# A change to a kernel

A Trainium2 kernel in raw Bass. Each change is traced through the code before it is run; then its result is given, and at the end why.

## The inputs

From the reference program:

~~~python
kernel_name = 'mk_conv_attn_hybrid_d2_conv_nhwc256_r4_432037'
~~~

The reference program's inputs, by name, type and shape:

~~~text
x: float32 [4, 16, 16, 64]
L0_conv_offset_w: float32 [3, 3, 64, 27]
L0_conv_offset_b: float32 [1, 1, 1, 27]
L0_conv_dcn_weight: float32 [64, 64, 3, 3]
L1_attn_w_qkv: float32 [768, 64]
L1_attn_w_out: float32 [64, 256]
L1_attn_b_out: float32 [64]
L1_attn_w1: float32 [256, 64]
L1_attn_wv: float32 [256, 64]
L1_attn_w2: float32 [64, 256]
L1_attn_ln1_g: float32 [64]
L1_attn_ln1_b: float32 [64]
L1_attn_ln2_g: float32 [64]
L1_attn_ln2_b: float32 [64]
L1_ffn_U_i: float32 [64, 64]
L1_ffn_V_i: float32 [64, 64]
L1_ffn_b_i: float32 [64]
L1_ffn_U_f: float32 [64, 64]
L1_ffn_V_f: float32 [64, 64]
L1_ffn_b_f: float32 [64]
L1_ffn_U_c: float32 [64, 64]
L1_ffn_V_c: float32 [64, 64]
L1_ffn_b_c: float32 [64]
L1_ffn_U_o: float32 [64, 64]
L1_ffn_V_o: float32 [64, 64]
L1_ffn_b_o: float32 [64]
~~~

## The kernel

This version passes the check below. Parts that the changes do not touch are left out, as marked.

~~~python
from contextlib import ExitStack
import numpy as np
import concourse.bass as bass
from concourse import mybir
F32 = mybir.dt.float32
BF16 = mybir.dt.bfloat16
ALU = mybir.AluOpType
ACT = mybir.ActivationFunctionType
AX = mybir.AxisListType
P = 128
B, SIDE, C = 4, 16, 64
N = SIDE * SIDE
TAPS = 9
OFFS = 3 * TAPS
OFFS2 = 2 * OFFS
ZC = TAPS * C // 2
HALVES = N // P
NHEADS, HD = 8, 32
HG = NHEADS * HD // P
HPG = NHEADS // HG
DFF = 256
FT = DFF // P
TT = 32
NT = N // TT
STEPS = TT
HC = C // 2
RING = 2 * STEPS
HATS_AT = 3
BATCH = 3
TOKENS_AT = (4, 7, 10)
CHANNELS_AT = (5, 8, 11)
KEYS_AT = (4, 7, 10)
VALUES_AT = (6, 9, 12)
SLOTS = 2 * BATCH
TURNS = 3
FIRST = -9
EXP_SHIFT = 20.0
HEADS = (11, 19)
FIRST_TILE_FROM = 18
PROJECT = 18
SUMMED = 21
WIDEN = 20
GELU = 20
PROJECTED = 19
GATED = 22
PRODUCT = 23
NARROW = 24
NARROWED = 26
STATS = (21, 26, 28)
AGGR = (22, 26, 29)
CENTRED = (24, 27)
SCALED = (25, 28, 30)
CELL_INPUT = 30
CELL_READY = 31
LEAD = 32
OUT_LAG = 2
GN_EPS = LN_EPS = 1e-5
COLS_LOAD = 4608
COLS_GROUPS = 4096
NS_STEP = 780
NS_FILL = 54
MOST = 3 * 512
COLS_EARLY = 512
NS_SCORES, NS_TURN, NS_WEIGH, NS_QUERIES = 570, 300, 320, 580
NS_PROJECT, NS_WIDEN, NS_NARROW, NS_INPUT, NS_PRELOAD, NS_STATES = 430, 545, 420, 140, 600, 210
K_ID, K_PAIR = 0, P
K_BASE = K_PAIR + P
K_GRID = K_BASE + HALVES * TAPS * 2
K_MASK = K_GRID + SIDE
K_END = K_MASK
CW_OW, CW_OB = 0, TAPS * OFFS2
CW_END = CW_OB + 1
AW_QKV, AW_OUT, AW_W1, AW_WV = 0, 768, 768 + HG * C, 768 + HG * C + DFF
AW_W2 = AW_WV + DFF
AW_BO = AW_W2 + FT * C
AW_END = AW_BO + 1
LW_V, LW_U, LW_END = 0, 3 * C, 6 * C
VEC_BO, VEC_G1, VEC_B1, VEC_G2, VEC_B2 = range(5)
def hybrid_kernel(nc, x_fm2, x_fm, conv_w, dcn_w, attn_w, lstm_w, vecs, consts, out):
    ctx = ExitStack()
    with ctx:
        def sb(name, shape, dt=F32):
            return ctx.enter_context(nc.sbuf_tensor(name, shape, dt))
        def bank(name):
            return ctx.enter_context(nc.psum_tensor(name, [P, 512], F32))
        def sem(name):
            return ctx.enter_context(nc.semaphore(name))
        X2 = sb("X2", [P, 2, N])
        X = sb("X", [C, B, N])
        CW = sb("CW", [P, CW_END])
        DW = sb("DW", [P, 2, TAPS * C])
        AW = sb("AW", [P, AW_END])
        LW = sb("LW", [C + 1, LW_END])
        VEC = sb("VEC", [P, 5, C])
        K = sb("K", [P, K_END])
        ident = K[:, K_ID:K_ID + P]
        pair = K[:, K_PAIR:K_PAIR + P]
        base = K[:, K_BASE:K_GRID].rearrange("p (h k d) -> p h k d", h=2, d=2)
        grid = K[:, K_GRID:K_GRID + SIDE]
        OW = CW[:, CW_OW:CW_OB].rearrange("p (t o) -> p t o", t=TAPS)
        OB = CW[0:OFFS2, CW_OB:CW_OB + 1]
        gstat = sb("gstat", [P, 2, 6])
        gmv = sb("gmv", [P, 2, 2])
        gsq = sb("gsq", [P, 2, 1])
        gme = sb("gme", [P, 2, 2])
        gvar = sb("gvar", [P, 2, 1])
        grs = sb("grs", [P, 2, 1])
        XN = sb("XN", [P, 2, SIDE + 2, SIDE + 2])
        XC = sb("XC", [P, 2, N])
        OM = sb("OM", [OFFS2, 2, N])
        POS = sb("POS", [P, 2, B, TAPS, HALVES])
        MK = sb("MK", [P, B, TAPS, HALVES])
        HAT = sb("HAT", [P, 2, B, TAPS, HALVES, SIDE])
        A = sb("A", [P, SLOTS, HALVES, N])
        AT = sb("AT", [P, SLOTS, 2, HALVES, P])
        Z = sb("Z", [P, 2, B, TAPS, C])
        T0F = sb("T0F", [C, B, N])
        T0 = sb("T0", [P, NT, C])
        st0 = sb("st0", [P, B, HALVES, 6])
        mv0 = sb("mv0", [P, B, HALVES, 2])
        rs0 = sb("rs0", [P, B, HALVES])
        T0T = sb("T0T", [P, B, HALVES, C])
        YT = sb("YT", [P, B, HALVES, 2, C])
        Y = sb("Y", [P, NT, C])
        YB = sb("YB", [P, NT, C])
        TB = sb("TB", [P, NT, C])
        YF = sb("YF", [P, B, N])
        KF = sb("KF", [P, HG, B, N])
        V = sb("V", [P, B, HALVES, NHEADS * HD])
        QS = sb("QS", [P, HG, B, TT])
        nmax = sb("nmax", [P, 2])
        rinv = sb("rinv", [P, 2])
        E = sb("E", [P, 2, N])
        ET = sb("ET", [P, 2, HALVES, P])
        O = sb("O", [P, HG, TT, B])
        AY = sb("AY", [P, P])
        R1 = sb("R1", [P, C])
        R2 = sb("R2", [P, C])
        X1 = sb("X1", [P, C])
        GE = sb("GE", [P, FT, P])
        FF = sb("FF", [P, FT, P])
        st = sb("st", [P, 3, 6])
        mv = sb("mv", [P, 3, 2])
        rs = sb("rs", [P, 3, 1])
        half_neg = sb("half_neg", [P, NT])
        T1 = sb("T1", [P, NT, C])
        LN3 = sb("LN3", [P, C])
        XT = sb("XT", [C + 1, NT, TT, B])
        VW = sb("VW", [P, 3, C])
        UW = sb("UW", [C + 1, 3, C])
        H = sb("H", [P, RING, B])
        SU = sb("SU", [C, B, 3])
        TO = sb("TO", [C, B])
        OUT = sb("OUT", [P, 2, C])
        FB = sb("FB", [P, 512], BF16)
        banks = [bank(f"bank{i}") for i in range(8)]
        b_misc, b_om, b_omt = banks[0], banks[1], banks[2]
        b_z = banks[3:8] + banks[0:1]
        b_at = banks[1:3] + banks[0:1]
        b_cv = banks[4:6]
        b_x, b_y, b_k = banks[3], banks[6], banks[7]
        b_c0, b_c1, b_cs, b_s0, b_s1, b_et, b_pv, b_t = banks
        b_cell = [b_c0, b_c1]
        b_s = [b_s0, b_s1]
        b_s_first = [b_s1, b_c1]
        b_et_first, b_pv_first = b_cs, b_c0
        CS = b_cs[C:P, 0:3 * B].rearrange("p (b q) -> p b q", q=3)
        TC = b_cs[C:P, 3 * B:4 * B]
        GT = b_cs[0:C, 0:3 * B].rearrange("p (b q) -> p b q", q=3)
        ld_x, ld_x1, ld_cw, ld_dw, ld_aw, ld_lw, ld_k, ld_v, zeroed, fb_zero, cs_zero = (sem(n) for n in (
            "ld_x", "ld_x1", "ld_cw", "ld_dw", "ld_aw", "ld_lw", "ld_k", "ld_v", "zeroed", "fb_zero", "cs_zero"))
        v_link = sem("v_link")
        p_link = sem("p_link")
        gn_sent, gn_avg, gn_var, gn_rs, xn_done, xc_done = (sem(n) for n in (
            "gn_sent", "gn_avg", "gn_var", "gn_rs", "xn_done", "xc_done"))
        om_mm, om_low, om_sb, omt_done, mask_act, dist, hat_abs, hat_act = (sem(n) for n in (
            "om_mm", "om_low", "om_sb", "omt_done", "mask_act", "dist", "hat_abs", "hat_act"))
# ... lines 178 to 197 left out
        GROUPS = [(b, k) for b in range(B) for k in range(TAPS)]
        UNITS = [(hg, b) for hg in range(HG) for b in range(B)]
        NU = len(UNITS)
        LAST = NT * STEPS
        def start(m):
            return m * STEPS - LEAD
        def at(g):
            return [(m, g - start(m)) for m in range(NT) if (FIRST if m else FIRST_TILE_FROM) <= g - start(m) < LEAD]
        def leaving(g):
            m, o = divmod(g - OUT_LAG, STEPS)
            return m - 1 if o == 0 and 1 <= m <= NT else None
        SCORES_AT = [-3] + [2 * u - 1 for u in range(1, NU)]
        EXP_AT = [2 * u for u in range(NU)]
        SUM_AT = [2 * u + 1 for u in range(NU)]
        TURN_AT = [2 * u + 2 for u in range(NU)]
        TURNED_AT = [2 * u + 3 for u in range(NU)]
        WEIGH_AT = [2 * u + 4 for u in range(NU)]
        def queries_at(m):
            return -6 if m == 1 else -9
        EVERY = range(start(0) + FIRST_TILE_FROM, LAST + OUT_LAG + 2)
        def unit(m, u):
            return UNITS[u] if m else (u % HG, u // HG)
        def score_bank(m, u):
            return (b_s if m else b_s_first)[u % 2]
        def sum_of(m, u):
            return score_bank(m, u)[:, N:N + 1]
        def queries_ready(m):
            return B + m
        def gate_out(m, gate, rows, cols):
            half, place = ((0, 0), (0, P), (C, 0))[gate]
            return b_cell[m % 2][half + rows.start:half + rows.stop, place + cols.start:place + cols.stop]
        @block.sync
        def _(sp):
            sp.dma_start(X2[:], x_fm2).then_inc(ld_x, 16)
            sp.dma_start(CW[:], conv_w).then_inc(ld_cw, 16)
            sp.dma_start(DW[:], dcn_w).then_inc(ld_dw, 16)
            sp.dma_start(AW[:], attn_w).then_inc(ld_aw, 16)
            sp.dma_start(VEC[:], vecs.rearrange("(o v) c -> o v c", o=1).to_broadcast([P, 5, C])).then_inc(ld_v, 16)
            for b in range(B):
                sp.wait_ge(t0_sb, b + 1)
                for q in range(P // TT):
                    sp.dma_start(T0[b:P:B, q::P // TT, :], T0T[TT * q:TT * (q + 1), b, :, :]).then_inc(t0_moved, 16)
                sp.wait_ge(y_done, b + 1)
                for q in range(P // TT):
                    sp.dma_start(Y[b:P:B, q::P // TT, :], YT[TT * q:TT * (q + 1), b, :, 0, :]).then_inc(y_moved, 16)
            for m in range(NT):
                sp.wait_ge(out_add, m + 1)
                if m >= 1:
                    sp.wait_ge(stored, 16 * m)
                sp.dma_start(out[m], OUT[:, m % 2, :]).then_inc(stored, 16)
            sp.wait_ge(stored, NT * 16)
        @block.gpsimd
        def _(pool):
            def link(ins, n=[0]):
                n[0] += 1
                ins.then_inc(p_link, 1)
                pool.wait_ge(p_link, n[0])
            nc.gpsimd.memset(XN[:], 0.0).then_inc(zeroed, 1)
            nc.gpsimd.memset(half_neg[:], -0.5).then_inc(zeroed, 1)
            nc.gpsimd.memset(H[:], 0.0).then_inc(zeroed, 1)
            nc.gpsimd.memset(VW[:], 0.0).then_inc(zeroed, 1)
            nc.gpsimd.memset(XT[:], 1.0).then_inc(zeroed, 1)
            nc.gpsimd.memset(SU[:], 1.0).then_inc(zeroed, 1)
            nc.gpsimd.memset(AY[:], 0.0).then_inc(zeroed, 1)
            pool.wait_ge(gn_var, 1)
            link(nc.gpsimd.tensor_scalar(gvar[:], gvar[:], GN_EPS, None, ALU.add))
            nc.gpsimd.tensor_tensor(grs[:, :, 0], gvar[:, :, 0], half_neg[:, 0:2], ALU.pow).then_inc(gn_rs, 1)
            pool.wait_ge(ld_lw, 16)
            for g, s in ((0, 0.5), (1, 1.0), (2, 0.5)):
                nc.gpsimd.tensor_scalar(VW[0:C, g, :], LW[0:C, LW_V + C * g:LW_V + C * (g + 1)], 0.5 * s, None,
                                        ALU.mult).then_inc(lw_done, 1)
                nc.gpsimd.tensor_scalar(UW[:, g, :], LW[:, LW_U + C * g:LW_U + C * (g + 1)], s, None,
                                        ALU.mult).then_inc(lw_done, 1)
            def first_root(b):
                pool.wait_ge(ln0_mv, b + 1)
                link(nc.gpsimd.tensor_scalar(rs0[:, b, :], mv0[:, b, :, 1], LN_EPS, None, ALU.add))
                nc.gpsimd.tensor_tensor(rs0[:, b, :], rs0[:, b, :], half_neg[:, 0:HALVES], ALU.pow).then_inc(ln0_rs, 1)
            def residuals():
                pool.wait_ge(ld_v, 16)
                pool.wait_ge(y_moved, 16 * B * P // TT)
                nc.gpsimd.tensor_tensor(YB[:], Y[:], VEC[:, VEC_BO:VEC_BO + 1, :].to_broadcast([P, NT, C]),
                                        ALU.add).then_inc(yb_done, 1)
                pool.wait_ge(t0_moved, 16 * B * P // TT)
                nc.gpsimd.tensor_tensor(TB[:], T0[:], VEC[:, VEC_B2:VEC_B2 + 1, :].to_broadcast([P, NT, C]),
                                        ALU.add).then_inc(yb_done, 1)
            def inverse_root(m, j):
                i = 3 * m + j + 1
                pool.wait_ge(t_mv, i)
                nc.gpsimd.tensor_scalar(rs[:, j, :], mv[:, j, 1:2], LN_EPS, None, ALU.add).then_inc(tp_link, 1)
                pool.wait_ge(tp_link, i)
                nc.gpsimd.tensor_tensor(rs[:, j, :], rs[:, j, :], half_neg[:, 0:1], ALU.pow).then_inc(t_rs, 1)
            def normalised(m, u):
                i = NU * m + u
                pool.wait_ge(e_inv, i + 1)
                nc.gpsimd.tensor_scalar(E[:, i % 2, :], E[:, i % 2, :], rinv[:, i % 2:i % 2 + 1], 1.0, ALU.mult, ALU.mult
                                        ).then_inc(e_norm, 1)
            for b in range(B - 1):
                first_root(b)
            normalised(0, 0)
            first_root(B - 1)
            for u in range(1, NU - 2):
                normalised(0, u)
            residuals()
            for g in EVERY:
                for m, o in at(g):
                    if m > 0 and o in SUM_AT:
                        normalised(m, SUM_AT.index(o))
                    if o in AGGR:
                        inverse_root(m, AGGR.index(o))
        @block.tensor
        def _(pe):
            def fill(cols, idle):
                while cols >= 128:
                    n = min(cols, 512)
                    nc.tensor.matmul(idle[:, 0:n], FB[:, 0:P], FB[:, 0:n], start=True, stop=True)
                    cols -= n
            pe.wait_ge(fb_zero, 1)
            fill(COLS_LOAD, banks[7])
            pe.wait_ge(ld_k, 16)
            pe.wait_ge(gn_sent, 2)
            nc.tensor.matmul(b_misc[:, 0:4], pair, gme[:].rearrange("p j s -> p (j s)"),
                             start=True, stop=True).then_inc(gn_avg, 1)
            fill(COLS_GROUPS, banks[7])
            pe.wait_ge(ld_cw, 16)
            pe.wait_ge(xn_done, 2)
            for t in range(TAPS):
                dy, dx = t // 3, t % 3
                r = slice(C * (t % 2), C * (t % 2) + OFFS2)
                mm = nc.tensor.matmul(b_om[r, :].rearrange("p (j y x) -> p j y x", j=2, y=SIDE), OW[:, t, :],
                                      XN[:, :, dy:dy + SIDE, dx:dx + SIDE], start=(t < 2), stop=(t >= TAPS - 2))
            mm.then_inc(om_mm, 1)
            def z(i):
                b, pt = divmod(i, 2)
                if i >= 3:
                    pe.wait_ge(z_sb, 2 * (i - 2))
                for m in range(2):
                    nc.tensor.matmul(b_z[2 * (i % 3) + m][:, 0:ZC],
                                     XC[:, b // 2, P * pt:P * (pt + 1)], DW[:, b % 2, ZC * m:ZC * (m + 1)],
                                     start=True, stop=True).then_inc(z_mm, 1)
            pe.wait_ge(ld_dw, 16)
            pe.wait_ge(xc_done, 2)
            z(0)
            for i in range(4):
                j, h = divmod(i, 2)
                if h == 0:
                    pe.wait_ge(om_sb, j + 1)
                mm = nc.tensor.transpose(b_omt[:, OFFS2 * i:OFFS2 * (i + 1)], OM[:, j, P * h:P * (h + 1)],
                                         ident[0:OFFS2, 0:OFFS2])
            mm.then_inc(omt_done, 1)
            for i in range(1, 2 * B):
                z(i)
            def turn(g):
                pe.wait_ge(a_done, g + 1)
                if g == 0:
                    pe.wait_ge(dist, 1)
                if g == 2:
                    pe.wait_ge(z_sb, 4 * B)
                elif g >= TURNS:
                    pe.wait_ge(at_sb, g - TURNS + 1)
                for pt in range(2):
                    for h in range(HALVES):
                        q = 2 * pt + h
                        mm = nc.tensor.transpose(b_at[g % TURNS][:, P * q:P * (q + 1)],
                                                 A[:, g % SLOTS, h, P * pt:P * (pt + 1)], ident)
                mm.then_inc(at_mm, 1)
            def gather(g):
                b, k = GROUPS[g]
                pe.wait_ge(at_sb, g + 1)
                if k == 0 and b >= 2:
                    pe.wait_ge(t0f_done, 2 * (b - 1))
                for pt in range(2):
                    mm = nc.tensor.matmul(b_cv[b % 2][C * pt:C * (pt + 1), 0:N], Z[:, pt, b, k, :],
                                          AT[:, g % SLOTS, pt, :, :], start=(k == 0), stop=(k == TAPS - 1))
                mm.then_inc(cv_mm, 1)
            def tokens(b):
                pe.wait_ge(t0f_done, 2 * (b + 1))
                if b == 0:
                    pe.wait_ge(z_sb, 4 * B)
                else:
                    pe.wait_ge(yf_done, b)
                for h in range(HALVES):
                    mm = nc.tensor.transpose(b_x[:, C * h:C * (h + 1)], T0F[:, b, P * h:P * (h + 1)], ident[0:C, 0:C])
                mm.then_inc(t0_mm, 1)
            def channels(b):
                pe.wait_ge(y_done, b + 1)
                for h in range(HALVES):
                    mm = nc.tensor.transpose(b_x[:, P * h:P * (h + 1)], YT[:, b, h, :, :].rearrange("p d c -> p (d c)"),
                                             ident)
                mm.then_inc(yt_mm, 1)
            def keys_queries(b):
# ... lines 388 to 393 left out
                for hg in range(HG):
                    r = slice(C * hg, C * (hg + 1))
                    nc.tensor.matmul((b_y, b_k)[hg][:, 0:N], AW[r, AW_QKV + 256 + P * hg:AW_QKV + 256 + P * (hg + 1)],
                                     YF[r, b, :], start=True, stop=True).then_inc(k_mm, 1)
                for hg in range(HG):
                    r = slice(C * hg, C * (hg + 1))
                    mm = nc.tensor.matmul((b_y, b_k)[hg][:, N:N + TT], AW[r, AW_QKV + P * hg:AW_QKV + P * (hg + 1)],
                                          YF[r, b, 0:TT], start=True, stop=True)
                mm.then_inc(q_mm, 1)
            def values(b):
                pe.wait_ge(k_sb, 2 * (b + 1))
                pe.wait_ge(q_done, b + 1)
                for h in range(HALVES):
                    r = slice(C * h, C * (h + 1))
                    mm = nc.tensor.matmul((b_y, b_k)[h][:, 0:256], YF[r, b, P * h:P * (h + 1)],
                                          AW[r, AW_QKV + 512:AW_QKV + 768], start=True, stop=True)
                mm.then_inc(v_mm, 1)
            def queries(m):
                pe.wait_ge(et_sb, NU * m)
                pe.wait_ge(r_done, 2 * m - 1)
                for hg in range(HG):
                    mm = nc.tensor.matmul(b_et[:, P * hg:P * (hg + 1)], AW[0:C, AW_QKV + P * hg:AW_QKV + P * (hg + 1)],
                                          YF[0:C, :, TT * m:TT * (m + 1)], start=True, stop=True)
                mm.then_inc(q_mm, 1)
            def scores(m, u):
# ... lines 419 to 431 left out
                for h in range(HPG):
                    r = slice(HD * h, HD * (h + 1))
                    mm = nc.tensor.matmul(score_bank(m, u)[r, 0:N], QS[r, hg, b, :], KF[r, hg, b, :], start=True, stop=True)
                mm.then_inc(s_mm, 1)
            def turn_probs(m, u):
# ... lines 437 to 445 left out
                for h in range(HALVES):
                    mm = nc.tensor.transpose((b_et if m else b_et_first)[:, P * h:P * (h + 1)],
                                             E[:, i % 2, P * h:P * (h + 1)], ident)
                mm.then_inc(et_mm, 1)
            def weigh(m, u):
# ... lines 451 to 459 left out
                for half in range(HALVES):
                    for h in range(HPG):
                        r = slice(HD * h, HD * (h + 1))
                        c = slice(P * hg + HD * h, P * hg + HD * (h + 1))
                        mm = nc.tensor.matmul((b_pv if m else b_pv_first)[r, P * hg + TT * b:P * hg + TT * (b + 1)],
                                              V[:, b, half, c], ET[:, i % 2, half, TT * h:TT * (h + 1)],
                                              start=(half == 0), stop=(half == HALVES - 1), skip_group_check=True)
                mm.then_inc(pv_mm, 1)
            for j in range(len(GROUPS) // BATCH + 1):
# ... lines 469 to 513 left out
            def project_turned(m, hg):
                pe.wait_ge(o_done, HG * m + hg + 1)
                if hg == 0 and m >= 1:
                    pe.wait_ge(xt_done, m)
                if hg == 0 and m >= 2:
                    pe.wait_ge(out_add, m - 1)
                mm = nc.tensor.matmul(b_t[0:C, 0:P], AW[:, AW_OUT + C * hg:AW_OUT + C * (hg + 1)],
                                      O[:, hg, :, :].rearrange("p t b -> p (t b)"), start=(hg == 0), stop=(hg == HG - 1),
                                      skip_group_check=True)
                if hg == HG - 1:
                    mm.then_inc(yf_mm, 1)
            def project(m, hg):
                pe.wait_ge(o_done, HG * m + hg + 1)
                mm = nc.tensor.matmul(b_et[:, 0:C], O[:, hg, :, :].rearrange("p t b -> p (t b)"),
                                      AW[:, AW_OUT + C * hg:AW_OUT + C * (hg + 1)], start=(hg == 0), stop=(hg == HG - 1),
                                      skip_group_check=True)
                if hg == HG - 1:
                    mm.then_inc(y_mm, 1)
            def widen(m, part):
                dst = (b_t, b_pv)[part]
                pe.wait_ge(ay_done, m + 1)
                for j in range(FT):
                    w = AW_W1 + P * (FT * part + j)
                    mm = nc.tensor.matmul(dst[:, P * j:P * (j + 1)], AW[:, w:w + P], AY[:], start=True, stop=True)
                mm.then_inc(h_mm, 1)
            def narrow(m):
                pe.wait_ge(ff_done, m + 1)
                for j in range(FT):
                    mm = nc.tensor.matmul(b_t[:, 0:C], FF[:, j, :], AW[:, AW_W2 + C * j:AW_W2 + C * (j + 1)],
                                          start=(j == 0), stop=(j == FT - 1))
                mm.then_inc(ff_mm, 1)
            def turn_input(m):
                pe.wait_ge(ln3_done, m + 1)
                nc.tensor.transpose(b_t[0:C, 0:P], LN3[:], ident).then_inc(xt_mm, 1)
            def turn_states(m):
                pe.wait_ge(h_done, STEPS * (m + 1))
                pe.wait_ge(xt_done, min(m + 2, NT))
                r = slice(STEPS * (m % 2), STEPS * (m % 2) + STEPS)
                nc.tensor.transpose(b_t[:, 0:C], H[0:C, r, :].rearrange("p s b -> p (s b)"), ident[0:C, 0:C]
                                    ).then_inc(out_mm, 1)
            def preload(m):
                pe.wait_ge(xt_done, m + 1)
                if m >= 2:
                    pe.wait_ge(gates, STEPS * (m - 1))
                    pe.wait_ge(o_gate, STEPS * (m - 1))
                else:
                    pe.wait_ge(lw_done, 6)
                    pe.wait_ge(zeroed, 7)
                for gate in range(3):
                    nc.tensor.matmul(gate_out(m, gate, slice(0, C), slice(0, P)), UW[:, gate, :],
                                     XT[:, m, :, :].rearrange("p s b -> p (s b)"), start=(gate != 1), stop=True,
                                     skip_group_check=True)
            def planned(g):
                ns = 0
                for m, o in at(g):
                    ns += NS_QUERIES * (o == queries_at(m)) + NS_SCORES * (o in SCORES_AT) + NS_WEIGH * (o in WEIGH_AT)
                    ns += NS_TURN * (o in TURN_AT) + NS_PROJECT * (o in (PROJECT, PROJECT + 1)) + NS_PROJECT // 2 * (o == PROJECT + 2)
                    ns += NS_WIDEN * (o in (WIDEN, WIDEN + 1)) + NS_NARROW * (o == NARROW)
                    ns += NS_INPUT * (o == CELL_INPUT) + NS_PRELOAD * (o == CELL_READY)
                return ns + NS_STATES * (leaving(g) is not None)
            def beside(g):
                for m, o in at(g):
# ... lines 576 to 598 left out
                    if o == NARROW:
                        narrow(m)
                if leaving(g) is not None:
                    turn_states(leaving(g))
            def gate_sums(m, s, gate):
                for r in (slice(0, HC), slice(HC, C)):
                    mm = nc.tensor.matmul(gate_out(m, gate, r, slice(B * s, B * (s + 1))), VW[0:C, gate, r],
                                          H[0:C, (STEPS * m + s - 1) % RING, :], start=False, stop=True,
                                          skip_group_check=True)
                return mm
            for g in EVERY:
# ... lines 610 to 625 left out
        def _(act):
# ... lines 627 to 630 left out
            act.wait_ge(gn_rs, 1)
            act.wait_ge(xn_done, 2)
            for j in range(2):
                nc.scalar.copy(XC[:, j, :].rearrange("p (y x) -> p y x", y=SIDE), XN[:, j, 1:SIDE + 1, 1:SIDE + 1]
                               ).then_inc(xc_done, 1)
            def z_out(i):
                b, pt = divmod(i, 2)
                for m in range(2):
                    act.wait_ge(z_mm, 2 * i + m + 1)
                    nc.scalar.copy(Z[:, pt, b, :, :].rearrange("p k f -> p (k f)")[:, ZC * m:ZC * (m + 1)],
                                   b_z[2 * (i % 3) + m][:, 0:ZC]).then_inc(z_sb, 1)
# ... lines 642 to 651 left out
            def hats_abs(b):
                v = HAT[:, :, b, :, :, :].rearrange("p d k h v -> p d (k h v)")
                act.wait_ge(dist, b + 1)
                nc.scalar.activation(v, v, ACT.Abs).then_inc(hat_abs, 1)
            def hats_relu(b):
                v = HAT[:, :, b, :, :, :].rearrange("p d k h v -> p d (k h v)")
                act.wait_ge(hat_abs, b + 1)
                nc.scalar.activation(v, v, ACT.Relu, bias=1.0, scale=-1.0).then_inc(hat_act, 1)
# ... lines 660 to 665 left out
            def tokens_out(b):
                act.wait_ge(t0_mm, b + 1)
                act.wait_ge(ln0_st, b + 1)
                nc.scalar.copy(T0T[:, b, :, :].rearrange("p h c -> p (h c)"), b_x[:, 0:P]).then_inc(t0_sb, 1)
            def channels_out(b):
                act.wait_ge(yt_mm, b + 1)
                nc.scalar.copy(YF[:, b, :], b_x[:, 0:N]).then_inc(yf_done, 1)
            def keys_out(b):
                for hg in range(HG):
                    act.wait_ge(k_mm, 2 * b + hg + 1)
                    if hg == 0:
                        act.wait_ge(q_done, b + 1)
                    nc.scalar.copy(KF[:, hg, b, :], (b_y, b_k)[hg][:, 0:N]).then_inc(k_sb, 1)
            def values_out(b):
                act.wait_ge(v_mm, b + 1)
                for h in range(HALVES):
                    nc.scalar.copy(V[:, b, h, :], (b_y, b_k)[h][:, 0:256]).then_inc(v_sb, 1)
            def exponents(m, u):
                i = NU * m + u
                act.wait_ge(s_max, i + 1)
                if i >= 2:
                    act.wait_ge(et_mm, i - 1)
                nc.scalar.activation(E[:, i % 2, :], score_bank(m, u)[:, 0:N], ACT.Sigmoid, bias=nmax[:, i % 2:i % 2 + 1],
                                     accum_out=sum_of(m, u)).then_inc(e_done, 1)
            def turned(m, u):
                i = NU * m + u
                act.wait_ge(et_mm, i + 1)
                if i >= 2:
                    act.wait_ge(pv_mm, i - 1)
                nc.scalar.copy(ET[:, i % 2, :, :].rearrange("p h q -> p (h q)"), (b_et if m else b_et_first)[:, 0:N]
                               ).then_inc(et_sb, 1)
# ... lines 697 to 724 left out
            exponents(0, 3)
            turned(0, 2)
            keys_out(3)
            exponents(0, 4)
            values_out(3)
            turned(0, 3)
            exponents(0, 5)
            turned(0, 4)
            exponents(0, 6)
            turned(0, 5)
            exponents(0, 7)
            turned(0, 6)
            turned(0, 7)
            def queries_out(m):
                act.wait_ge(q_mm, B + m)
                act.wait_ge(s_mm, NU * m)
                nc.scalar.mul(QS[:].rearrange("p g b t -> p (g b t)"), b_et[:, 0:2 * P], HD ** -0.5).then_inc(q_done, 1)
            def gelu(m):
                act.wait_ge(h_mm, 2 * m + 1)
                ge = GE[:].rearrange("p j q -> p (j q)")
                nc.scalar.activation(ge, b_t[:, 0:FT * P], ACT.Erf, scale=2 ** -0.5).then_inc(ge_done, 1)
            act.wait_ge(zeroed, 7)
            for g in EVERY:
                if 0 <= g < LAST:
                    m, s = divmod(g, STEPS)
                    act.wait_ge(ig_mm, g + 1)
                    nc.scalar.activation(GT[:, :, 1:3].rearrange("p b g -> p g b"),
                                         b_cell[m % 2][0:C, 0:2 * P].rearrange("p (g s b) -> p g s b", g=2, b=B)[:, :, s, :],
                                         ACT.Tanh).then_inc(gates, 1)
                    act.wait_ge(o_mm, g + 1)
                    nc.scalar.activation(TO[:], gate_out(m, 2, slice(0, C), slice(B * s, B * (s + 1))), ACT.Tanh
                                         ).then_inc(o_gate, 1)
                    act.wait_ge(cell, g + 1)
                    nc.scalar.activation(TC, CS[:, :, 2], ACT.Tanh, scale=0.5).then_inc(tanh_c, 1)
                for m, o in at(g):
                    if m > 0 and o == queries_at(m) + 1:
                        queries_out(m)
                    if m > 0 and o in EXP_AT:
                        exponents(m, EXP_AT.index(o))
                    if m > 0 and o in TURNED_AT:
                        turned(m, TURNED_AT.index(o))
                    if o == PROJECTED:
                        act.wait_ge(yf_mm, m + 1)
                        nc.scalar.activation(AY[0:C, :], b_t[0:C, 0:P], ACT.Identity, bias=AW[0:C, AW_BO:AW_BO + 1]
                                             ).then_inc(ay_done, 1)
                    if o == GELU:
                        gelu(m)
        @block.vector
        def _(dve):
            def link(ins, n=[0]):
                n[0] += 1
                ins.then_inc(v_link, 1)
                dve.wait_ge(v_link, n[0])
            nc.vector.memset(FB[:], 0.0).then_inc(fb_zero, 1)
            dve.wait_ge(ld_x, 16)
            for j in range(2):
                ins = nc.vector.bn_stats(gstat[:, j, :], X2[:, j, :])
            link(ins)
            for j in range(2):
                ins = nc.vector.bn_aggr(gmv[:, j, :], gstat[:, j, :])
            link(ins)
            nc.vector.tensor_copy(gme[:, :, 0:1], gmv[:, :, 0:1]).then_inc(gn_sent, 1)
            link(nc.vector.tensor_tensor(gsq[:], gmv[:, :, 0:1], gmv[:, :, 0:1], ALU.mult))
            nc.vector.tensor_tensor(gme[:, :, 1:2], gsq[:], gmv[:, :, 1:2], ALU.add).then_inc(gn_sent, 1)
            dve.wait_ge(gn_avg, 1)
            link(nc.vector.tensor_copy(gmv[:].rearrange("p j s -> p (j s)"), b_misc[:, 0:4]))
            link(nc.vector.tensor_tensor(gsq[:], gmv[:, :, 0:1], gmv[:, :, 0:1], ALU.mult))
            nc.vector.tensor_tensor(gvar[:], gmv[:, :, 1:2], gsq[:], ALU.subtract).then_inc(gn_var, 1)
            dve.wait_ge(zeroed, 7)
            dve.wait_ge(gn_rs, 1)
            for j in range(2):
                nc.vector.tensor_scalar(XN[:, j, 1:SIDE + 1, 1:SIDE + 1],
                                        X2[:, j, :].rearrange("p (y x) -> p y x", y=SIDE),
                                        gmv[:, j, 0:1], grs[:, j, :], ALU.subtract, ALU.mult).then_inc(xn_done, 1)
            for j in range(2):
                dve.wait_ge(om_low, j + 1)
                nc.vector.tensor_tensor(OM[:, j, :], b_om[C:C + OFFS2, N * j:N * (j + 1)], OM[:, j, :], ALU.add
                                        ).then_inc(om_sb, 1)
            dve.wait_ge(ld_k, 16)
            dve.wait_ge(omt_done, 1)
            dve.wait_ge(mask_act, 4)
            for i in range(4):
                j, h = divmod(i, 2)
                src = b_omt[:, OFFS2 * i:OFFS2 * (i + 1)].rearrange("p (b o) -> p b o", b=2)[:, :, 0:18].rearrange(
                    "p b (k d) -> p b k d", d=2)
                for bb in range(2):
                    ins = nc.vector.tensor_tensor(POS[:, :, 2 * j + bb, :, h].rearrange("p d k -> p k d"),
                                                  src[:, bb], base[:, h], ALU.add)
            link(ins)
            pos = POS[:].rearrange("p d b k h -> p (d b k h)")
            nc.vector.tensor_scalar(MK[:], MK[:], 0.5, 0.5, ALU.mult, ALU.add)
            link(nc.vector.tensor_scalar(pos, pos, 0.0, float(SIDE + 1), ALU.max, ALU.min))
            def distances(b):
                kh = TAPS * HALVES
                p_b = POS[:, :, b, :, :].rearrange("p d k h -> p d (k h)")
                nc.vector.tensor_tensor(HAT[:, :, b, :, :, :].rearrange("p d k h v -> p d (k h) v"),
                                        p_b[:, :, :, None].to_broadcast([P, 2, kh, SIDE]),
                                        grid[:, None, None, :].to_broadcast([P, 2, kh, SIDE]),
                                        ALU.subtract).then_inc(dist, 1)
            def masked(b):
                dve.wait_ge(hat_act, b + 1)
                v = HAT[:, 0, b, :, :, :].rearrange("p k h v -> p (k h) v")
                m = MK[:, b, :, :].rearrange("p k h -> p (k h)")
                link(nc.vector.tensor_tensor(v, v, m[:, :, None].to_broadcast([P, TAPS * HALVES, SIDE]), ALU.mult))
            def sampled(b):
                dve.wait_ge(cv_mm, TAPS * (b + 1))
                if b == 0:
                    dve.wait_ge(ld_x1, 16)
                low, high = (b_cv[b % 2][C * i:C * (i + 1), 0:N] for i in range(2))
                nc.vector.tensor_tensor(T0F[:, b, :], low, X[:, b, :], ALU.add).then_inc(t0f_done, 1)
                dve.wait_ge(t0f_done, 2 * b + 1)
                nc.vector.tensor_tensor(T0F[:, b, :], high, T0F[:, b, :], ALU.add).then_inc(t0f_done, 1)
            def token_stats(b):
                dve.wait_ge(t0_mm, b + 1)
                for h in range(HALVES):
                    ins = nc.vector.bn_stats(st0[:, b, h, :], b_x[:, C * h:C * (h + 1)])
                ins.then_inc(ln0_st, 1)
                dve.wait_ge(ln0_st, b + 1)
                for h in range(HALVES):
                    ins = nc.vector.bn_aggr(mv0[:, b, h, :], st0[:, b, h, :])
                ins.then_inc(ln0_mv, 1)
            def token_norm(b):
                dve.wait_ge(ln0_rs, b + 1)
                dve.wait_ge(t0_sb, b + 1)
                for h in range(HALVES):
                    ins = nc.vector.tensor_scalar(YT[:, b, h, :, :], T0T[:, b, h, None, :].to_broadcast([P, 2, C]),
                                                  mv0[:, b, h, 0:1], rs0[:, b, h:h + 1], ALU.subtract, ALU.mult)
                ins.then_inc(y_done, 1)
            def first_queries(b):
                dve.wait_ge(q_mm, b + 1)
                for hg in range(HG):
                    ins = nc.vector.tensor_scalar(QS[:, hg, b, :], (b_y, b_k)[hg][:, N:N + TT], HD ** -0.5, None, ALU.mult)
                ins.then_inc(q_done, 1)
            def largest(m, u):
                i = NU * m + u
                dve.wait_ge(s_mm, i + 1)
                nc.vector.tensor_reduce(nmax[:, i % 2:i % 2 + 1], score_bank(m, u)[:, 0:N], AX.X, ALU.max, negate=True
                                        ).then_inc(s_neg, 1)
            def shifted(m, u):
                i = NU * m + u
                dve.wait_ge(s_neg, i + 1)
                nc.vector.tensor_scalar(nmax[:, i % 2:i % 2 + 1], nmax[:, i % 2:i % 2 + 1], EXP_SHIFT, None, ALU.subtract
                                        ).then_inc(s_max, 1)
            def inverse_sum(m, u):
                i = NU * m + u
                dve.wait_ge(e_done, i + 1)
                if i >= 2:
                    dve.wait_ge(e_norm, i - 1 - (0 if m == 0 else 2))
                nc.vector.reciprocal(rinv[:, i % 2:i % 2 + 1], sum_of(m, u)).then_inc(e_inv, 1)
            def normalised(u):
                dve.wait_ge(e_inv, u + 1)
                nc.vector.tensor_scalar(E[:, u % 2, :], E[:, u % 2, :], rinv[:, u % 2:u % 2 + 1], None, ALU.mult
                                        ).then_inc(e_first, 1)
            distances(0)
            distances(1)
            for g, (b, k) in enumerate(GROUPS):
# ... lines 881 to 887 left out
                nc.vector.tensor_tensor(A[:, g % SLOTS, :, :].rearrange("p h (y x) -> p h y x", y=SIDE),
                                        HAT[:, 0, b, k, :, :, None].to_broadcast(sh),
                                        HAT[:, 1, b, k, :, None, :].to_broadcast(sh), ALU.mult).then_inc(a_done, 1)
                j, last = divmod(g, BATCH)
                if last == BATCH - 1 and j in TOKENS_AT:
# ... lines 893 to 931 left out
            def heads_out(m, hg):
                dve.wait_ge(pv_mm, NU * m + B * (hg + 1) if m else NU)
                if m >= 1:
                    dve.wait_ge(y_mm, m)
                nc.vector.tensor_copy(O[:, hg, :, :].rearrange("p t b -> p b t"),
                                      (b_pv if m else b_pv_first)[:, P * hg:P * (hg + 1)].rearrange("p (b t) -> p b t", b=B)).then_inc(o_done, 1)
            def norm_stats(m, j, src):
                nc.vector.bn_stats(st[:, j, :], src).then_inc(st_done, 1)
            def norm_aggr(m, j):
                dve.wait_ge(st_done, 3 * m + j + 1)
                nc.vector.bn_aggr(mv[:, j, :], st[:, j, :]).then_inc(t_mv, 1)
            def norm_apply(m, j, dst, src):
                dve.wait_ge(t_rs, 3 * m + j + 1)
                return nc.vector.tensor_scalar(dst, src, mv[:, j, 0:1], rs[:, j, :], ALU.subtract, ALU.mult)
            def centre(m, j, r, gain):
                dve.wait_ge(t_mv, 3 * m + j + 1)
                nc.vector.scalar_tensor_tensor(out=r, in0=r, scalar=mv[:, j, 0:1], in1=VEC[:, gain, :],
                                               op0=ALU.subtract, op1=ALU.mult).then_inc(centred, 1)
            def scale(m, j, dst, r, bias):
                dve.wait_ge(centred, 2 * m + j + 1)
                dve.wait_ge(t_rs, 3 * m + j + 1)
                return nc.vector.scalar_tensor_tensor(out=dst, in0=r, scalar=rs[:, j, :], in1=bias,
                                                      op0=ALU.mult, op1=ALU.add)
            def beside_gates(g):
                for m, o in at(g):
# ... lines 957 to 966 left out
                    if o == SUMMED:
                        dve.wait_ge(y_mm, m + 1)
                        if m == 0:
                            dve.wait_ge(yb_done, 1)
                        nc.vector.tensor_tensor(R1[:], b_et[:, 0:C], YB[:, m, :], ALU.add).then_inc(r_done, 1)
                    if m == 0 and o == AGGR[0]:
                        norm_aggr(m, 0)
                    if o == GATED:
                        ge = GE[:].rearrange("p j q -> p (j q)")
                        dve.wait_ge(ge_done, m + 1)
                        nc.vector.scalar_tensor_tensor(out=ge, in0=ge, scalar=1.0, in1=b_t[:, 0:FT * P],
                                                       op0=ALU.add, op1=ALU.mult).then_inc(gated, 1)
                    if o == CENTRED[0]:
                        centre(m, 0, R1[:], VEC_G1)
                    if o == SCALED[0]:
                        scale(m, 0, X1[:], R1[:], VEC[:, VEC_B1, :]).then_inc(x1_done, 1)
                    if o == PRODUCT:
                        dve.wait_ge(gated, m + 1)
                        dve.wait_ge(h_mm, 2 * m + 2)
                        nc.vector.tensor_tensor(FF[:].rearrange("p j q -> p (j q)"), b_pv[:, 0:FT * P],
                                                GE[:].rearrange("p j q -> p (j q)"), ALU.mult).then_inc(ff_done, 1)
                    if o == NARROWED:
                        dve.wait_ge(ff_mm, m + 1)
                        dve.wait_ge(x1_done, m + 1)
                        nc.vector.scalar_tensor_tensor(out=R2[:], in0=b_t[:, 0:C], scalar=0.5, in1=X1[:],
                                                       op0=ALU.mult, op1=ALU.add).then_inc(r_done, 1)
                    if o == STATS[1]:
                        dve.wait_ge(r_done, 2 * m + 2)
# ... lines 995 to 1005 left out
                    if o == CELL_READY:
                        dve.wait_ge(xt_mm, m + 1)
                        nc.vector.tensor_copy(XT[0:C, m, :, :].rearrange("p t b -> p (t b)"), b_t[0:C, 0:P]
                                              ).then_inc(xt_done, 1)
                if leaving(g - 1) is not None:
                    m = leaving(g - 1)
                    dve.wait_ge(out_mm, m + 1)
                    if m >= 2:
                        dve.wait_ge(stored, 16 * (m - 1))
                    nc.vector.scalar_tensor_tensor(out=OUT[:, m % 2, :], in0=b_t[:, 0:C], scalar=0.5, in1=T1[:, m, :],
                                                   op0=ALU.mult, op1=ALU.add).then_inc(out_add, 1)
            def beside_tanh(g):
                for m, o in at(g):
# ... lines 1019 to 1032 left out
            for g in EVERY:
                cell_step = 0 <= g < LAST
                if cell_step:
# ... lines 1036 to 1039 left out
                    nc.vector.scalar_tensor_tensor(out=SU[:, :, 2], in0=H[0:C, (g - 1) % RING, :], scalar=0.5,
                                                   in1=CS[:, :, 2], op0=ALU.mult, op1=ALU.mult).then_inc(u_done, 1)
                beside_gates(g)
                if cell_step:
                    dve.wait_ge(gates, g + 1)
                    dve.wait_ge(u_done, g + 1)
                    nc.vector.tensor_tensor_scan(CS.rearrange("p b q -> p (b q)"),
                                                 GT.rearrange("p b q -> p (b q)"),
                                                 SU[:].rearrange("p b q -> p (b q)"), 0.0,
                                                 op0=ALU.mult, op1=ALU.add).then_inc(cell, 1)
                beside_tanh(g)
                if cell_step:
# ... lines 1052 to 1055 left out
                    nc.vector.scalar_tensor_tensor(out=H[0:C, g % RING, :], in0=TO[:], scalar=1.0, in1=TC,
                                                   op0=ALU.add, op1=ALU.mult).then_inc(h_done, 1)
def shape_constants():
    k = np.zeros((P, K_END), np.float32)
    p = np.arange(P)
    k[p, K_ID + p] = 1.0
    k[:, K_PAIR:K_PAIR + P] = np.where(p[:, None] // 2 == p[None, :] // 2, 0.5, 0.0)
    base = np.zeros((P, HALVES, TAPS, 2), np.float32)
    for h in range(HALVES):
# ... lines 1065 to 1105 left out
def kernel(**inputs):
    import concourse.bacc as _bacc
    from concourse.bass_utils import run_bass_kernel_spmd as _run
    nc = _bacc.Bacc("TRN2", target_bir_lowering=False, num_devices=1)
    arrays = packed(inputs)
    args = [nc.dram_tensor(f"in_{n}", a.shape, F32, kind="ExternalInput").ap() for n, a in arrays.items()]
    out = nc.dram_tensor("out_0_dram", (NT, P, C), F32, kind="ExternalOutput").ap()
    hybrid_kernel(nc, *args, out)
    r = _run(nc, [{f"in_{n}": a for n, a in arrays.items()}], core_ids=[0])
    tiles = r.results[0]["out_0_dram"].reshape(NT, TT, B, C)
    return tiles.transpose(2, 0, 1, 3).reshape(B, SIDE, SIDE, C)
~~~

## The check

Each version is built for the chip and then run in the instruction-level simulator with its race detector on. The run must end, and the outputs must be finite and agree with the reference within bounds. A version can fail by a data race, a semaphore race, a deadlock, NaN or inf, wrong values, a read of memory that it has not written, or a refusal by the build. The simulator fills memory that was never written with NaN and refuses most reads of bytes that still belong to an earlier tile. The race detector takes semaphore waits and drains, with what follows from them, as order. Queue order serves between TensorE's matmuls and transposes, except in the row-tile case below; on another engine it does not order a compute instruction's write after an earlier compute instruction's read, whatever the distance. It also counts as data races, when nothing orders them, two engines on one PSUM bank and 32-partition quadrant, reads included; two matmuls from different row tiles of one tiling mode into one bank and quadrant; and two Pool instructions in which different Q7 cores both read or both write the same 16 partitions, the cores being counted from each operand's start partition. A wait on an engine's compute instruction covers its earlier compute instructions. Most reads of SBUF or PSUM bytes last written under another tensor's name are refused, padding included.

## Change 1, to the kernel above

~~~diff
--- before.py
+++ after.py
@@ -102,7 +102,8 @@
         gstat = sb("gstat", [P, 2, 6])
         gmv = sb("gmv", [P, 2, 2])
         gsq = sb("gsq", [P, 2, 1])
-        gme = sb("gme", [P, 2, 2])
+        gneg = sb("gneg", [P, 2])
+        gavg = sb("gavg", [P, 2])
         gvar = sb("gvar", [P, 2, 1])
         grs = sb("grs", [P, 2, 1])
         XN = sb("XN", [P, 2, SIDE + 2, SIDE + 2])
@@ -259,8 +260,8 @@
             nc.gpsimd.memset(XT[:], 1.0).then_inc(zeroed, 1)
             nc.gpsimd.memset(SU[:], 1.0).then_inc(zeroed, 1)
             nc.gpsimd.memset(AY[:], 0.0).then_inc(zeroed, 1)
+            pool.wait_ge(zeroed, 7)
             pool.wait_ge(gn_var, 1)
-            link(nc.gpsimd.tensor_scalar(gvar[:], gvar[:], GN_EPS, None, ALU.add))
             nc.gpsimd.tensor_tensor(grs[:, :, 0], gvar[:, :, 0], half_neg[:, 0:2], ALU.pow).then_inc(gn_rs, 1)
             pool.wait_ge(ld_lw, 16)
             for g, s in ((0, 0.5), (1, 1.0), (2, 0.5)):
@@ -314,9 +315,11 @@
             pe.wait_ge(fb_zero, 1)
             fill(COLS_LOAD, banks[7])
             pe.wait_ge(ld_k, 16)
+            pe.wait_ge(gn_sent, 1)
+            nc.tensor.matmul(b_misc[:, 0:2], pair, gmv[:, :, 0], start=True, stop=True)
+            nc.tensor.matmul(b_misc[:, 2:4], pair, gmv[:, :, 1], start=True, stop=False)
             pe.wait_ge(gn_sent, 2)
-            nc.tensor.matmul(b_misc[:, 0:4], pair, gme[:].rearrange("p j s -> p (j s)"),
-                             start=True, stop=True).then_inc(gn_avg, 1)
+            nc.tensor.matmul(b_misc[:, 2:4], pair, gsq[:, :, 0], start=False, stop=True).then_inc(gn_avg, 1)
             fill(COLS_GROUPS, banks[7])
             pe.wait_ge(ld_cw, 16)
             pe.wait_ge(xn_done, 2)
@@ -782,20 +785,24 @@
             link(ins)
             for j in range(2):
                 ins = nc.vector.bn_aggr(gmv[:, j, :], gstat[:, j, :])
-            link(ins)
-            nc.vector.tensor_copy(gme[:, :, 0:1], gmv[:, :, 0:1]).then_inc(gn_sent, 1)
-            link(nc.vector.tensor_tensor(gsq[:], gmv[:, :, 0:1], gmv[:, :, 0:1], ALU.mult))
-            nc.vector.tensor_tensor(gme[:, :, 1:2], gsq[:], gmv[:, :, 1:2], ALU.add).then_inc(gn_sent, 1)
+            ins.then_inc(gn_sent, 1)
+            dve.wait_ge(gn_sent, 1)
+            for j in range(2):
+                ins = nc.vector.tensor_scalar(gsq[:, j, :], gmv[:, j, 0:1], gmv[:, j, 0:1], GN_EPS, ALU.mult, ALU.add)
+            ins.then_inc(gn_sent, 1)
             dve.wait_ge(gn_avg, 1)
-            link(nc.vector.tensor_copy(gmv[:].rearrange("p j s -> p (j s)"), b_misc[:, 0:4]))
-            link(nc.vector.tensor_tensor(gsq[:], gmv[:, :, 0:1], gmv[:, :, 0:1], ALU.mult))
-            nc.vector.tensor_tensor(gvar[:], gmv[:, :, 1:2], gsq[:], ALU.subtract).then_inc(gn_var, 1)
+            nc.vector.tensor_scalar(gneg[:], b_misc[:, 0:2], -1.0, None, ALU.mult)
+            link(nc.vector.tensor_copy(gavg[:], b_misc[:, 0:2]))
+            for j in range(2):
+                ins = nc.vector.scalar_tensor_tensor(out=gvar[:, j, :], in0=gneg[:, j:j + 1], scalar=gavg[:, j:j + 1],
+                                                     in1=b_misc[:, 2 + j:3 + j], op0=ALU.mult, op1=ALU.add)
+            ins.then_inc(gn_var, 1)
             dve.wait_ge(zeroed, 7)
             dve.wait_ge(gn_rs, 1)
             for j in range(2):
                 nc.vector.tensor_scalar(XN[:, j, 1:SIDE + 1, 1:SIDE + 1],
                                         X2[:, j, :].rearrange("p (y x) -> p y x", y=SIDE),
-                                        gmv[:, j, 0:1], grs[:, j, :], ALU.subtract, ALU.mult).then_inc(xn_done, 1)
+                                        gneg[:, j:j + 1], grs[:, j, :], ALU.add, ALU.mult).then_inc(xn_done, 1)
             for j in range(2):
                 dve.wait_ge(om_low, j + 1)
                 nc.vector.tensor_tensor(OM[:, j, :], b_om[C:C + OFFS2, N * j:N * (j + 1)], OM[:, j, :], ALU.add
~~~

### Trace

1. The hunks in order.
 - Allocation: `gme` [P,2,2] goes; `gneg` [P,2] and `gavg` [P,2] come.
 - Pool: the linked `tensor_scalar` adding GN_EPS to `gvar` goes; `pool.wait_ge(zeroed, 7)` comes before `pool.wait_ge(gn_var, 1)`.
 - PE: one matmul into `b_misc[:, 0:4]` becomes three, into columns 0:2 (from `gmv[:, :, 0]`) and 2:4 (from `gmv[:, :, 1]`, then `gsq[:, :, 0]`), with waits on `gn_sent` 1 and 2.
 - DVE: `bn_aggr` increments `gn_sent`; `gsq` becomes mean²+eps; `gneg`, `gavg` and `gvar` are formed from PSUM; XN uses `gneg` with ALU.add.

2. Names. Does any printed line still read `gme`? Its old readers were the PE matmul and two DVE writers, all replaced. The left-out lines 178 to 197 lie among the semaphore declarations, and the left-out ACT lines 627 to 630 precede `act.wait_ge(gn_rs, 1)`; nothing printed shows a use there. Space: the old name held 16 bytes per partition, the new pair 8 each.

3. Arithmetic. For partition p and pair partner q, `pair` holds 0.5 on the 2×2 block and is symmetric. Columns 0:2 give the averaged mean M. Columns 2:4 give avg(var) + avg(mean² + eps) = E[x²] + eps. Then `gvar` = (−M)·M + E[x²] + eps, which is group variance plus eps. Pool raises that to the power `half_neg` = −0.5. The removed eps add is covered by the `gsq` eps. XN = (X2 + (−M))·grs, equal to the old subtract form.

4. Accumulation flags. Columns 0:2 use start=True, stop=True; columns 2:4 use start=True then start=False. Does a later start clear bits that an open group needs? Order on PE: the first group finishes, the second start clears bits of the whole bank across all quadrants, writes 2:4 and sets their bits, then the third adds. The Trainium skill (PSUM page) says the start clears bits, not data, so columns 0:2 keep their values. The group that accumulates is never interrupted: no matmul lies between the two other than a wait. Closed. Both fill matmuls go to `banks[7]`, not bank 0.

5. Moving operands. `gmv[:, :, 0]` is [P,2] with step 2, and `gsq[:, :, 0]` is [P,2] with step 1. All fp32, K=128, N=2; the output is 128 partitions by 2 columns. `pair` is an fp32 stationary operand. Legal.

6. DVE to PE order. `bn_aggr` for j=0 and j=1 run in order, the second with `ins.then_inc(gn_sent, 1)`. PE waits for 1 and reads `gmv` of both j; a wait on an engine's compute instruction covers its earlier compute instructions. `gsq`: two `tensor_scalar`, the second increments to 2; PE waits for 2 before reading `gsq`. Could `gn_sent` reach 1 otherwise? Both increments are DVE, and the second follows `dve.wait_ge(gn_sent, 1)`, so the increments are ordered. PE's wait for 1 and the second increment: the value only grows, and the first increment alone can satisfy 1. Closed.

7. The `link` counter. The removed `link(ins)` after `bn_aggr` and two others lower the count; `link` counts its own calls, so later waits remain consistent: first `link` gives 1 after `bn_stats`, the next gives 2 after `gavg`. On Pool, the first `link` call is now in `first_root(0)`, with value 1. Consistent also.

8. `gsq` operands: `gmv[:, j, 0:1]` is both the in0 tensor and the pointer scalar, then GN_EPS immediate with op1 add. One pointer scalar, one immediate, both fp32, same quadrant start 0. `dve.wait_ge(gn_sent, 1)` makes `gmv` visible. The two instructions write disjoint `gsq` bytes.

9. DVE read of bank 0. `dve.wait_ge(gn_avg, 1)` rests on the third matmul, and the earlier two complete in program order as the TensorE page says. After that, does another engine touch bank 0 while DVE reads? The next PE writers of `banks[0]` are `b_z[5]`, used by z(2), m=1. It comes after `pe.wait_ge(xn_done, 2)`, which DVE raises after `gvar` reads. `xn_done` is a later DVE instruction, so its wait covers those reads. ACT's first copy out of bank 0 needs that z. Closed.

10. `gneg` and `gavg`. `gneg` is written without increment, then `gavg` with `link`; waiting on the second covers the first. Both writes precede the `scalar_tensor_tensor`, which reads in0=`gneg[:, j:j+1]` (SBUF), scalar=`gavg[:, j:j+1]` (SBUF pointer), in1=`b_misc[:, 2+j:3+j]` (PSUM). Tensor inputs from PSUM number one, within the PSUM page's limit of one. SBUF inputs both start at partition 0. Output [P,1] matches `gvar[:, j, :]`.

11. Overwrites. The old code rewrote `gmv`; now `gmv` is untouched after `bn_aggr`, so no write-after-read against PE. `gsq` is written once. `gvar` is no longer updated by Pool: DVE writes, Pool reads after `gn_var` 1, which sits on j=1 and covers j=0.

12. Pool. Does removing `link` lose an order for `half_neg`? The old path was `p_link`, whose wait covered the earlier memset. The new `pool.wait_ge(zeroed, 7)` follows seven memsets, each adding 1, so all seven are complete, `half_neg` included. `grs[:, :, 0]`, `gvar[:, :, 0]` and `half_neg[:, 0:2]` are all [P,2] SBUF, on their own cores' partitions. Later `VW` writes over the memset of `VW` are ordered by the same wait, as formerly by the `p_link` wait.

13. XN. Scalars `gneg[:, j:j+1]` and `grs[:, j, :]` are both fp32 [P,1]. `gneg` is complete by the link wait; `grs` by `dve.wait_ge(gn_rs, 1)`; the XN border by `zeroed` 7. Does ACT or anything printed need `gmv` as a mean later? No printed reader does.

14. Precision: the variance is a difference E[x²] − M² in fp32, as before, with eps added earlier. For ordinary inputs the change is a rounding. On fp32 matmul accuracy the Trainium skill gives no fault here.

15. Weighing. No fault was found. The riskiest new access is the third matmul accumulating into columns 2:4 of bank 0 beside the finished columns 0:2; the line `nc.tensor.matmul(b_misc[:, 2:4], pair, gmv[:, :, 1], start=True, stop=False)` directly ahead of it leaves those bits set, and `dve.wait_ge(gn_avg, 1)` closes the read. The forecast is that the version passes.

Verdict before the run: it passes the check (chance of passing: 90 in 100).

### Result

The version passed the check. It also gave the right result on a Trainium2 chip.

## Why change 1 passed

A near version failed with a data race:

~~~text
RaceCondition: Single-core race (core 0)
READ(half_neg) without proper synchronization with prior op WRITE(half_neg) which is Pool instruction #6, but this READ is only synchronized with Pool instructions through #4.
Prior Instruction I-124 :  PL Memset out=[dt.float32@half_neg_set:[[8, 128], [1, 8]]] mode=Const constant=3204448256  update:S[zeroed]++1
Current Instruction I-131 :  PL TensorTensor wait:S[gn_var]>=1 out=[dt.float32@grs_set:[[2, 128], [1, 2]]] in=[dt.float32@gvar_set:[[2, 128], [1, 2]], dt.float32@half_neg_set:[[8, 128], [1, 2]]] op=AluOpType.pow  update:S[gn_rs]++1
~~~

From that version to this one:

~~~diff
--- before.py
+++ after.py
@@ -261,4 +261,5 @@
             nc.gpsimd.memset(SU[:], 1.0).then_inc(zeroed, 1)
             nc.gpsimd.memset(AY[:], 0.0).then_inc(zeroed, 1)
+            pool.wait_ge(zeroed, 7)
             pool.wait_ge(gn_var, 1)
             nc.gpsimd.tensor_tensor(grs[:, :, 0], gvar[:, :, 0], half_neg[:, 0:2], ALU.pow).then_inc(gn_rs, 1)
~~~

The easiest place to break was Pool's read of `half_neg`. The change removes `link(nc.gpsimd.tensor_scalar(gvar[:], gvar[:], GN_EPS, None, ALU.add))`. That link incremented `p_link` on a Pool instruction issued after all seven memsets and waited for it, so its wait also covered `nc.gpsimd.memset(half_neg[:], -0.5)`. Without it, `pool.wait_ge(gn_var, 1)` waits only on Vector work.

The near version lacks `pool.wait_ge(zeroed, 7)`. Its message names the pair: the Memset I-124 writing `half_neg`, and the TensorTensor I-131 that reads it with only `wait:S[gn_var]>=1`; the read is synchronized with Pool through #4, the write is #6. The added line waits for seven increments from seven memsets, so the write is complete.

The deciding rule comes from the check and the message: Pool issue order alone does not order this read after the write. On the PSUM side, the second `start=True` in bank 0 clears bits, not data, by the Trainium skill's PSUM page. Columns 0:2 are already final, and only columns 2:4 accumulate afterwards.

The trace in hindsight. The forecast was right. Step 12 decided it: it asked whether removing `link` loses the order for `half_neg` and closed that with seven increments against `pool.wait_ge(zeroed, 7)`; the near version's message confirms the danger. Step 2 rested partly on left-out lines when it said no printed line still reads `gme`; the build and run settle that doubt. The run also settles, for the simulator, the accumulation of step 4 and the operands of steps 8 and 10; the reported chip run gave the right result too.

To carry over. When a change removes a linked Pool instruction, list every earlier Pool write that its wait also covered, such as a memset constant, and find the wait that now orders each later read of it.
